# A change to a kernel

A Trainium2 kernel in raw Bass. Each change is traced through the code before it is run; then its result is given, and at the end why.

## The inputs

The reference program's inputs, by name, type and shape:

~~~text
x: float32 [3125, 256]
src: int32 [50000]
dst: int32 [50000]
L0_gnn_W1: float32 [256, 128]
L0_gnn_b1: float32 [128]
L0_gnn_W2: float32 [128, 256]
L0_gnn_b2: float32 [256]
L0_ffn_Wr: float32 [256, 8]
L0_ffn_br: float32 [8]
L0_ffn_W1: float32 [8, 256, 512]
L0_ffn_b1: float32 [8, 512]
L0_ffn_W2: float32 [8, 512, 256]
L0_ffn_b2: float32 [8, 256]
L0_ffn_gamma: float32 [256]
L0_ffn_beta: float32 [256]
L1_gnn_W: float32 [256, 256]
L1_gnn_att_src: float32 [4, 64]
L1_gnn_att_dst: float32 [4, 64]
L1_gnn_bias: float32 [256]
L1_ffn_gate_w: float32 [256, 8]
L1_ffn_gate_b: float32 [8]
L1_ffn_W1: float32 [8, 256, 512]
L1_ffn_b1: float32 [8, 512]
L1_ffn_W2: float32 [8, 512, 256]
L1_ffn_b2: float32 [8, 256]
~~~

## The kernel

This version passes the check below. Parts that the changes do not touch are left out, as marked.

~~~python
from contextlib import ExitStack
import concourse.bass as bass
from concourse import mybir
ALU = mybir.AluOpType
ACT = mybir.ActivationFunctionType
AX = mybir.AxisListType
F32 = mybir.dt.float32
BF16 = mybir.dt.bfloat16
F16 = mybir.dt.float16
I32 = mybir.dt.int32
P = 128
N, D = 3125, 256
E = 50000
HID = 128
NB = -(-N // P)
TAIL = N - (NB - 1) * P
NPAD = NB * P
# ... lines 18 to 24 left out
NE = 8
# ... lines 26 to 41 left out
VG = -(-(N + GU) // P)
# ... lines 43 to 50 left out
CMPW = 8
assert STEPS == ET + VG - 1 and STEPS % (2 * CHK) == 0 and VG * P == CMPW * STEPS and RING % BT == 0
BIG = 1e38
SLOPE = 0.2
TJ = (2 * N + NE * (P - 1)) // P
GRP = 8
# ... lines 57 to 63 stand in the diff
CAP = float(-(-N * 5 // (4 * NE)))
assert NB == NG * GB
UE = 256
UT = -(-E // UE)
UG = 8
GRPS = -(-UT // UG)
VB = -(-(N + GRPS) // P)
# ... lines 71 to 73 left out
HOT = 3
PER = 4 * HOT
WK = -(-(UT + WN) // PER) * PER
KW = NB * WIN
ABLK = NB * P
MEMW = 53200
# ... lines 80 to 85 stand in the diff
    def value(self):
        return self.n if self.i is None else self.i * self.per + self.n
    def mark(self, ins):
        self.n += 1
        return ins.then_inc(self.sem, 1)
    def link(self, ins):
        self.mark(ins)
        self.eng.wait_ge(self.sem, self.value())
    def enter(self, i, per):
        self.i, self.per, self.first = i, per, self.n
# ... lines 96 to 99 left out
def build(nc, a, out):
    with ExitStack() as ctx:
        mem = ctx.enter_context(nc.sbuf_tensor("mem", [P, MEMW], F32))
        place = [0]
        def sb(name, shape, dt=F32, at=None):
            if at is not None:
                place[0] = at
            size = 1
            for n in shape[1:]:
                size *= n
            words = -(-size * mybir.dt.size(dt) // 4)
            ap = mem[0:shape[0], place[0]:place[0] + words]
            place[0] += words
            assert place[0] <= MEMW, (name, place[0])
            if dt != F32:
                ap = ap.bitcast(dt)[:, 0:size]
            names = ["a", "b", "c", "d"][:len(shape) - 1]
            return ap if len(names) == 1 else ap.rearrange("p (" + " ".join(names) + ") -> p " + " ".join(names), **dict(zip(names, shape[1:])))
        def row():
            return -(-place[0] // LINE) * LINE
        def sem(name):
            return ctx.enter_context(nc.semaphore(name))
        units = nc.dram_tensor("units", (UT, UE), I32).ap()
        table3 = nc.dram_tensor("table3", (NPAD, ROW), F32).ap()
        table_d = nc.dram_tensor("table_d", (DUMP + NPAD, HEADS), F32).ap()
        xn_d = nc.dram_tensor("xn_d", (NPAD, XROW), F32).ap()
        eps = sb("eps", [P, 1])
        one = sb("one", [P, 1])
        iotaP = sb("iotaP", [P, 1])
# ... lines 129 to 133 left out
        iotaC = sb("iotaC", [P, P])
# ... lines 135 to 138 left out
        zeros = sb("zeros", [P, KW], BF16, at=place[0] - 2 * HID)
        place[0] += 2 * HID - KW // 2
        RPX = sb("RPX", [P, NB], I32)
        TID = sb("TID", [P, 2, EC], I32)
# ... lines 143 to 155 left out
        base = place[0]
# ... lines 157 to 170 left out
        RG = sb("RG", [P, WK + 2 * LINE], I32, at=row())
        iotaH = sb("iotaH", [P, KW], F16)
        assert place[0] <= second + NB * 3 * HID // 2
        SI2 = sb("SI2", [P, 2, UE], I32, at=base)
        DI2 = sb("DI2", [P, 2, UE], I32)
# ... lines 176 to 179 left out
        SRCI = sb("SRCI", [P, WK, 2], I32)
        SLI = sb("SLI", [P, WK, 2], I32)
# ... lines 182 to 184 left out
        WI = sb("WI", [P, WK], I32)
        iotaV = sb("iotaV", [P, VB * P])
        CMPV = sb("CMPV", [P, 2, VB * P], BF16)
        CMPD = sb("CMPD", [P, 2, NPAD], BF16)
        EL2 = sb("EL2", [P, 2], I32)
        EP2 = sb("EP2", [P, 2], I32)
# ... lines 191 to 196 left out
        tcI = sb("tcI", [P, 2], I32)
        tcS = sb("tcS", [P, 2], I32)
        tcM = sb("tcM", [P, 2], I32)
        tcO = sb("tcO", [P, 2])
        DMC = sb("DMC", [P, 3])
        TDI = sb("TDI", [P, NB], I32)
# ... lines 203 to 208 left out
        ROWS = sb("ROWS", [P, NB, UE], I32)
        LT = sb("LT", [P, GB, UE])
        XL = sb("XL", [P, NB, D])
        XTL = sb("XTL", [P, 2, NPAD])
# ... lines 213 to 221 left out
        X = sb("X", [P, NB, D], at=base)
# ... lines 223 to 225 left out
        IDX = sb("IDX", [P, STEPS], I32)
        DLOC = sb("DLOC", [P, STEPS])
        RG2 = sb("RG2", [P, STEPS], I32, at=row())
# ... lines 229 to 245 left out
        XTF = sb("XTF", [P, NB * ROW])
        XT = XTF[:, 0:2 * NPAD].rearrange("p (k n) -> p k n", k=2)
# ... lines 248 to 252 left out
        ring = sb("ring", [P, RING, ROW], at=ringAt)
# ... lines 254 to 270 left out
        SI = sb("SI", [P, EC, P], I32, at=late)
        DI = sb("DI", [P, EC, P], I32)
        SF = sb("SF", [P, EC, P])
        DF = sb("DF", [P, EC, P])
        S = sb("S", [P, EC, STEPS])
# ... lines 276 to 278 left out
        WIB = sb("WIB", [P, STEPS], I32)
        EPI = sb("EPI", [P, EC], I32)
        ENI = sb("ENI", [P, EC], I32)
        ELI = sb("ELI", [P, EC], I32)
        EPV = sb("EPV", [P, EC], I32)
        EPU = sb("EPU", [P, 1], I32)
# ... lines 285 to 317 left out
        topf = sb("topf", [P, NE])
        sel = sb("sel", [NE, 3])
        gate = sb("gate", [P, 2, NE])
        gbbc = sb("gbbc", [P, NE])
        b1r32 = sb("b1r32", [NE * FC, P])
        CW = sb("CW", [P, NB, NE])
        TRI = sb("TRI", [P, P], BF16)
# ... lines 325 to 331 stand in the diff
        ringf = shared
        ohf = OH[:, :, :, :].rearrange("p h s n -> p (h s n)")
        GT = ringf[:, 0:NB * NE * NE].rearrange("p (b e j) -> p b e j", e=NE, j=NE)
        EQ = ringf[:, NB * NE * NE:2 * NB * NE * NE].rearrange("p (b e j) -> p b e j", e=NE, j=NE)
        o = 2 * NB * NE * NE
        def over(size):
            nonlocal o
            o += size
            return ringf[:, o - size:o]
        RK = over(NB * NE).rearrange("p (b e) -> p b e", e=NE)
        SELB = over(NB * NE // 2).bitcast(BF16)
        TEF = over(TJ)
        TEI = over(TJ).bitcast(I32)
        sizes = over(NE)
        sizesI = over(NE).bitcast(I32)
        ntiles = over(NE)
        upto = over(NE)
        POS = over(NB * 2).rearrange("p (b s) -> p b s", s=2)
        POSI = over(NB * 2).bitcast(I32).rearrange("p (b s) -> p b s", s=2)
        valid = over(1)
        early = TEF[:, 0:NE]
        PAIR = 2 * NB
        iotaF = over(P // 2).bitcast(F16)
        LOI = over(PAIR).bitcast(I32)
        HII = over(PAIR).bitcast(I32)
        LOH = over(PAIR).bitcast(F16).rearrange("p (m e) -> p m e", e=2)
        HIH = over(PAIR).bitcast(F16).rearrange("p (m e) -> p m e", e=2)
        IDXT = over(TJ).bitcast(I32)
# ... lines 360 to 365 stand in the diff
        assert o <= 8192
        HIT = GT.rearrange("p b e j -> p (b e j)")[:, 0:PAIR * TJ // 2].bitcast(BF16).rearrange("p (m n) -> p m n", n=TJ)
        VALS = XTF[:, 0:PAIR * TJ].bitcast(BF16).rearrange("p (m w n) -> p m w n", w=2, n=TJ)
        TOT = GT.rearrange("p b e j -> p (b e j)")[:, 0:NB * NE]
        INCL = GT.rearrange("p b e j -> p (b e j)")[:, NB * NE:2 * NB * NE]
        OFF = GT.rearrange("p b e j -> p (b e j)")[:, 2 * NB * NE:3 * NB * NE]
        SLOT = EQ.rearrange("p b e j -> p (b e j)")[:, 0:NB * NE].rearrange("p (b e) -> p b e", e=NE)
        SLOTM = EQ.rearrange("p b e j -> p (b e j)")[:, NB * NE:2 * NB * NE].rearrange("p (b e) -> p b e", e=NE)
        TCMP = EQ.rearrange("p b e j -> p (b e j)")[:, 2 * NB * NE:2 * NB * NE + TJ * NE].rearrange("p (t e) -> p t e", e=NE)
        W2A = [ohf.rearrange("p (e d) -> p e d", e=NE)] + [hf[:, c * NE * D:(c + 1) * NE * D].rearrange("p (e d) -> p e d", e=NE) for c in range(FC - 1)]
        XST = LOTW[:, 0:XBUF * XROW].rearrange("p (u d) -> p u d", d=XROW)
        XSTT = XTF[:, 768:1280].rearrange("p (u k n) -> p u k n", u=2, k=2)
        HTT = XTF[:, 1280:2304].rearrange("p (u f n) -> p u f n", u=2, f=FC)
        YST = XTF[:, 4864:4864 + YBUF * D].rearrange("p (u d) -> p u d", d=D)
# ... lines 380 to 387 left out
        consts = sem("consts")
# ... lines 389 to 426 left out
        inv_done = sem("inv_done")
        experts_in = sem("experts_in")
        b2_in = sem("b2_in")
        xs_in = [sem(f"xs_in{u}") for u in range(XBUF // 2)]
        tile_t_ps = sem("tile_t_ps")
        tile_x_ready = sem("tile_x_ready")
        first_in = [sem(f"first_in{u}") for u in range(2)]
        tile_h_ps = sem("tile_h_ps")
        tile_h_ready = sem("tile_h_ready")
        tile_y_ps = sem("tile_y_ps")
# ... lines 437 to 443 stand in the diff
        std2_ready = sem("std2_ready")
        ln2_ready = sem("ln2_ready")
        tr2_ready = sem("tr2_ready")
        xt2_ready = sem("xt2_ready")
        h3_ps = sem("h3_ps")
        h3_ready = sem("h3_ready")
# ... lines 450 to 457 left out
        ad_clear = sem("ad_clear")
# ... lines 459 to 519 left out
        def _(sp):
# ... lines 521 to 530 left out
                else:
                    sp.dma_start(XL[:, g * GB:NB - 1, :], a["x"][g * GB * P:(NB - 1) * P, :].rearrange("(b p) d -> p b d", p=P)).then_inc(x_in[g], 16)
                    sp.dma_start(XL[0:TAIL, NB - 1, :], a["x"][(NB - 1) * P:N, :]).then_inc(x_in[g], 16)
            sp.wait_ge(edges_in, 16 * 8)
            sp.dma_start(units[0:P, :], DI2[:, 0, :]).then_inc(units_out, 16)
            sp.dma_start(units[P:UT, :], DI2[0:UT - P, 1, :]).then_inc(units_out, 16)
            sp.wait_ge(window_out, 20)
            clear = (DUMP + NPAD) * HEADS // (P * P)
            sp.dma_start(table_d.rearrange("(p k w) h -> p k (w h)", p=P, k=clear), zeros[:, 0:2 * P].bitcast(F32).unsqueeze(1).broadcast_to([P, clear, P])).then_inc(ad_clear, 16)
            sp.dma_start(out[NPAD:OUTR, :].rearrange("p (k w) -> p k w", k=2), zeros[:, 0:2 * P].bitcast(F32).unsqueeze(1).broadcast_to([P, 2, P])).then_inc(ad_clear, 16)
            sp.wait_ge(picked, VB)
            sp.dma_start(W2[:, :], a["L0_gnn_W2"]).then_inc(w_in, 16)
            sp.dma_start(b2bc[:, :], a["L0_gnn_b2"].partition_broadcast(P)).then_inc(w_in, 16)
            sp.wait_ge(agg_ps, VB + 4)
            for g in range(NG):
                if g < NG - 1:
                    sp.dma_start(X[:, g * GB:(g + 1) * GB, :], a["x"][g * GB * P:(g + 1) * GB * P, :].rearrange("(b p) d -> p b d", p=P)).then_inc(x_in[g], 16)
                else:
                    sp.dma_start(X[:, g * GB:NB - 1, :], a["x"][g * GB * P:(NB - 1) * P, :].rearrange("(b p) d -> p b d", p=P)).then_inc(x_in[g], 16)
                    sp.dma_start(X[0:TAIL, NB - 1, :], a["x"][(NB - 1) * P:N, :]).then_inc(x_in[g], 16)
# ... lines 551 to 580 left out
            taken = [sp.alloc_register(f"taken{k}") for k in range(2)]
            sp.load(taken, topi[0:1, 0:2])
            for k in range(2):
                e = sp.snap(taken[k], min_val=0, max_val=NE - 1)
                sp.dma_start(W1E[:, k, :, :], ff0["W1"].rearrange("e (k p) f -> p e k f", p=P)[:, bass.ds(e, 1), :, :]).then_inc(w_ready[k], 16)
                sp.dma_start(W2E[:, k, :, :], ff0["W2"].rearrange("e (c p) d -> p e c d", p=P)[:, bass.ds(e, 1), :, :]).then_inc(w_ready[k], 16)
# ... lines 587 to 603 left out
            for c in range(len(CH)):
                sp.wait_ge(x_ready, 2 * NG + c + 1)
                if c < len(CH) - 1:
                    sp.dma_start(out[C0[c] * P:(C0[c] + CH[c]) * P, :].rearrange("(b p) d -> p b d", p=P), X[:, C0[c]:C0[c] + CH[c], :]).then_inc(out_in, 16)
                else:
                    sp.dma_start(out[C0[c] * P:N, :], X[0:TAIL, C0[c], :]).then_inc(out_in, 16)
                sp.wait_ge(ln3_ready, c + 1)
                sp.dma_start(xn_d[C0[c] * P:(C0[c] + CH[c]) * P, 0:D].rearrange("(b p) d -> p b d", p=P), XN[:, C0[c]:C0[c] + CH[c], :]).then_inc(xn_out, 16)
            for c in range(1, FC):
                sp.dma_start(W2A[c], ff1["W2"][:, c * P:(c + 1) * P, :].rearrange("e p d -> p e d")).then_inc(experts_in, 16)
            sp.wait_ge(routed, 1)
            sp.dma_start(xn_d[:, D:XROW].rearrange("(b p) e -> p b e", p=P), CW[:, :, :]).then_inc(xn_out, 16)
# ... lines 616 to 622 stand in the diff
            pool.memset(DI2[:, :, :], PADROW).then_inc(pads, 1)
            pool.memset(EP2[:, :], PADROW).then_inc(pads, 1)
            pool.wait_ge(pads, 3)
            pool.memset(EP2[0:1, 0:1], 0).then_inc(pads, 1)
            pool.memset(XL[:, NB - 1, :], 0.0).then_inc(pads, 1)
            pool.iota(iotaC[:, :], [[1, P]], base=0, channel_multiplier=0, allow_small_or_imprecise_dtypes=True).then_inc(consts, 1)
            pool.iota(iotaP[:, :], [[0, 1]], base=0, channel_multiplier=1, allow_small_or_imprecise_dtypes=True).then_inc(consts, 1)
            pool.iota(tc2[:, :], [[P, 2]], base=0, channel_multiplier=1, allow_small_or_imprecise_dtypes=True).then_inc(consts, 1)
            pool.iota(tc2m[:, :], [[P, 2]], base=-1, channel_multiplier=1, allow_small_or_imprecise_dtypes=True).then_inc(consts, 1)
            pool.iota(iotaV[:, :], [[1, VB * P]], base=0, channel_multiplier=0, allow_small_or_imprecise_dtypes=True).then_inc(consts, 1)
            pool.iota(DMC[:, :], [[-P, 3]], base=2 * P + 1, channel_multiplier=1, allow_small_or_imprecise_dtypes=True).then_inc(consts, 1)
            pool.iota(DV[:, :], [[P, NB]], base=0, channel_multiplier=1, allow_small_or_imprecise_dtypes=True).then_inc(consts, 1)
            pool.iota(iotaH[:, :], [[1, KW]], base=0, channel_multiplier=0, allow_small_or_imprecise_dtypes=True).then_inc(consts, 1)
            pool.iota(tcol[:, :], [[P, EC]], base=0, channel_multiplier=1, allow_small_or_imprecise_dtypes=True).then_inc(consts, 1)
            pool.memset(zeros[:, :], 0.0).then_inc(consts, 1)
            pool.memset(eps[:, :], EPS).then_inc(consts, 1)
            pool.memset(one[:, :], 1.0).then_inc(consts, 1)
            pool.memset(ones1[:, :], 1.0).then_inc(consts, 1)
            pool.memset(RP[:, NB:NB + 1], float(UT * UE)).then_inc(consts, 1)
            pool.memset(identX[:, :], 0.0).then_inc(consts, 1)
            pool.memset(identb[:, :], 0.0).then_inc(consts, 1)
            pool.memset(SH1[:, :], 0.0).then_inc(consts, 1)
            pool.memset(SH2[:, :], 0.0).then_inc(consts, 1)
            pool.wait_ge(consts, 18)
            for sq, off, n in ((identX, 1, P + 1), (identb, 0, P), (SH1, -1, P), (SH2, P - 1, P)):
                pool.affine_select(out=sq[:, :], in_=sq[:, :], compare_op=ALU.not_equal, fill=1.0, base=off,
                                   pattern=[[-1, n]], channel_multiplier=1).then_inc(consts, 1)
            pool.wait_ge(units_out, 32)
            pool.wait_ge(units_ready, 2)
            for b in range(NB):
                pool.indirect_dma_start(ROWS[:, b, :], None, units[:, :],
                                        bass.IndirectOffsetOnAxis(ap=TDI[:, b:b + 1], axis=0)).then_inc(row_in[b // GB], 16)
            pool.iota(TID[:, 0, :], [[P, EC]], base=0, channel_multiplier=1).then_inc(gat_consts, 1)
            pool.iota(TID[:, 1, :], [[P, EC]], base=-1, channel_multiplier=1).then_inc(gat_consts, 1)
            pool.iota(DMG[:, :], [[-P, 2]], base=P + 1, channel_multiplier=1, allow_small_or_imprecise_dtypes=True).then_inc(gat_consts, 1)
# ... lines 658 to 663 left out
            for n in range(2):
                for v in range(VB):
                    if n * VB + v >= 2:
                        pool.wait_ge(picked, n * VB + v - 1)
                    if n == 1 and v == 11:
                        pool.wait_ge(agg_ps, VB + 10)
                        pool.memset(SI[:, :, :], 0).then_inc(plan_pads, 1)
                        pool.memset(DI[:, :, :], NPAD - 1).then_inc(plan_pads, 1)
                        pool.memset(EPI[:, :], NPAD - 1).then_inc(plan_pads, 1)
                        pool.memset(ENI[:, :], NPAD - 1).then_inc(plan_pads, 1)
                        pool.memset(EPU[:, :], 1 << 20).then_inc(plan_pads, 1)
                        pool.iota(iotaK[:, :], [[1, STEPS]], base=0, channel_multiplier=0, allow_small_or_imprecise_dtypes=True).then_inc(gat_consts, 1)
# ... lines 676 to 678 left out
                    for j in (1, 2):
                        ins = pool.tensor_scalar(CV[:, (n * VB + v) % 2, j, :], iotaC[:, :], DM[:, j, v:v + 1], None, ALU.is_equal)
                    ins.then_inc(pick_ready, 1)
            pool.wait_ge(picked, 2 * VB)
            pool.wait_ge(o_ps, NB)
            pool.memset(TRI[:, :], 1.0).then_inc(consts, 1)
            pool.memset(ones[:, :], 1.0).then_inc(consts, 1)
            pool.memset(keep[:, :, :], 1.0).then_inc(consts, 1)
            pool.wait_ge(consts, CONSTS + 3)
            pool.memset(keep[:, :, 0:1], 0.0).then_inc(consts, 1)
            pool.affine_select(out=TRI[:, :], in_=TRI[:, :], compare_op=ALU.is_gt, fill=0.0, base=0,
                               pattern=[[1, P]], channel_multiplier=-1).then_inc(consts, 1)
            pool.wait_ge(consts, CONSTS + 5)
            pool.wait_ge(ad_clear, 32)
            for c in range(len(CH)):
                pool.wait_ge(h3_ready, C0[c] + CH[c])
                for b in range(C0[c], C0[c] + CH[c]):
                    pool.indirect_dma_start(table_d[:, :], bass.IndirectOffsetOnAxis(ap=RPX[:, b:b + 1], axis=0), H[:, b, D + HEADS:ROW], None).then_inc(ad_out, 16)
            pool.wait_ge(t_out, 16 * len(CH))
            for c in range(EC):
                pool.indirect_dma_start(ADF[:, c, :], None, table3[:, :],
                                        bass.IndirectOffsetOnAxis(ap=DI[:, c, 0:1], axis=0)).then_inc(first_ad, 16)
            for t in range(ET):
# ... lines 702 to 705 left out
                pool.indirect_dma_start(ring[:, t % RING, :], None, table3[:, :],
                                        bass.IndirectOffsetOnAxis(ap=IDX[:, t:t + 1], axis=0)).then_inc(row_in[t // BT % (RING // BT)], 16)
# ... lines 708 to 710 left out
            for b in range(NB):
                for j in range(2):
                    ins = pool.tensor_scalar(CVA[:, b, j, :], iotaC[:, :], DMV[:, 1 - j, b + j:b + j + 1], None, ALU.is_equal)
# ... lines 714 to 722 left out
                    pool.wait_ge(own_scaled, c + 1)
                    pool.tensor_tensor(rows, rows, biasbc[:, :].unsqueeze(1).broadcast_to([P, n, D]), ALU.add).then_inc(self_done, 1)
            def fetch_rows(j):
                if j >= XBUF:
                    pool.wait_ge(tile_t_ps, j - XBUF + 1)
# ... lines 728 to 739 stand in the diff
                fetch_rows(j)
            pool.wait_ge(inv_done, 2)
            pool.wait_ge(out_in, 16 * len(CH))
            pool.wait_ge(ad_clear, 32)
            for j in range(TJ):
                add_rows(j)
                if j + XBUF < TJ:
                    fetch_rows(j + XBUF)
        @block.scalar
        def _(act):
# ... lines 750 to 755 left out
            act.wait_ge(consts, CONSTS)
# ... lines 757 to 788 left out
            def window_pair(bank, to):
                return (adj[:, to:to + ABLK] if isinstance(to, int) else adj[:, bass.ds(to, ABLK)]).rearrange("p (h v) -> p h v", h=NB)[:, :, 0:2 * WIN].rearrange("p h (w v) -> p h w v", w=2),                     flat[:, bass.ds(bank, 1024)].rearrange("p (w n) -> p w n", w=2)[:, :, 0:KW].rearrange("p w (h v) -> p h w v", h=NB)
            EV = PER // 2
            regs = [act.alloc_register(f"act_w{u}") for u in range(4 * EV)]
            for i in range(WK // PER):
                if i % 2 == 0:
                    n = min(2 * EV, WK // 2 - i * EV)
                    act.load(regs[0:n], RG[64:65, i * EV:i * EV + n])
                    act.load(regs[2 * EV:2 * EV + n], RG[96:97, i * EV:i * EV + n])
                for u in range(EV):
                    bank = act.snap(regs[i % 2 * EV + u], min_val=0, max_val=6 * 512)
                    to = act.snap(regs[(2 + i % 2) * EV + u], min_val=0, max_val=(VB - 1) * ABLK + P - 2 * WIN)
# ... lines 801 to 864 left out
            pool_of = regs + [act.alloc_register(f"act_s{u}") for u in range(4 * CHK - 4 * EV)]
            step_regs = [[pool_of[(2 * i + n) * CHK:(2 * i + n + 1) * CHK] for n in range(2)] for i in range(2)]
            def fetch(q, n):
                row = (34, 96)[n]
                if q < STEPS // CHK:
                    act.load(step_regs[q % 2][n], RG2[row:row + 1, q * CHK:(q + 1) * CHK])
            def take_step(k):
# ... lines 872 to 875 left out
                bank = act.snap(step_regs[q % 2][0][u], min_val=0, max_val=3 * 512)
                to = act.snap(step_regs[q % 2][1][u], min_val=0, max_val=(VG - 1) * ROW)
# ... lines 878 to 880 left out
                act.activation(Uf[:, bass.ds(to, ROW)], flat[:, bass.ds(bank, ROW)], ACT.Copy).then_inc(st_out, 1)
# ... lines 882 to 917 left out
            for c in range(len(CH) + 1):
# ... lines 919 to 926 left out
                if c < len(CH):
                    act.wait_ge(shift_ready, c + 1)
                    for b in range(C0[c], C0[c] + CH[c]):
                        ins = act.activation(XN[:, b, :], X[:, b, :], ACT.Identity, bias=shift[:, b:b + 1], scale=rstd[:, b:b + 1])
# ... lines 931 to 937 left out
            regs = [pool_of[i * GRP:(i + 1) * GRP] for i in range(2)]
            def expert_of(j):
                return act.snap(regs[j // GRP % 2][j % GRP], min_val=0, max_val=NE - 1)
            def fetch_first(j):
                if j % GRP == 0:
                    act.load(regs[j // GRP % 2], TEI[0:1, j:j + GRP])
                act.dma_start(W1T[:, j % 2, :, :], a["L1_ffn_W1"].rearrange("e (k p) f -> p e k f", p=P)[:, bass.ds(expert_of(j), 1), :, :]).then_inc(first_in[j % 2], 16)
            fetch_first(0)
            fetch_first(1)
            for j in range(TJ):
                act.wait_ge(tile_h_ps, j + 1)
                if j + 2 < TJ:
# ... lines 950 to 953 left out
                for f in range(FC):
                    act.activation(HTT[:, j % 2, f, :], ps[:, 2 + j % 2, f * P:(f + 1) * P], ACT.Gelu, bias=biasT[:, bass.ds(e * FC + f, 1)]).then_inc(tile_h_ready, 1)
        @block.tensor
        def _(pe):
            pe.sem_inc(step_ps, 4)
            pe.sem_inc(window_out, 2)
            pe.wait_ge(consts, CONSTS)
# ... lines 961 to 1005 left out
            for bank in (6, 7):
                pe.matmul(ps[:, bank, 0:KW], zeros[:, 0:P], zeros[:, :], start=True, stop=False, skip_group_check=True)
            pe.matmul(ps[:, 0, 0:KW], zeros[:, 0:P], zeros[:, :], start=True, stop=False, skip_group_check=True).then_inc(step_ps, 1)
            regs = [pe.alloc_register(f"pe_w{u}") for u in range(2 * PER)]
            front = 2 * LINE
            pe.load(regs[0:front], RG[0:1, 0:front])
            pe.load(regs[PER:PER + front], RG[32:33, 0:front])
            with pe.Fori(0, WK // PER) as i:
                for m in range(2 * HOT):
# ... lines 1015 to 1017 left out
                    for u in range(2):
                        bank = pe.snap(regs[2 * m + u], min_val=0, max_val=7 * 512)
                        clear = pe.snap(regs[PER + 2 * m + u], min_val=0, max_val=7 * 512)
                        for j in range(2):
                            c = 2 * u + j
                            ins = pe.matmul(flat[:, bass.ds(bank, KW)], OHS[:, h, c, :], KEYS[:, h, c, :], start=False, stop=False, skip_group_check=True)
# ... lines 1024 to 1026 left out
                        pe.matmul(flat[:, bass.ds(clear, KW)], zeros[:, 0:P], zeros[:, :], start=True, stop=False, skip_group_check=True)
                    if m == 0:
                        pe.load(regs[front:PER], RG[0:1, bass.ds(i * PER + front, PER - front)])
                    if m == 1:
                        pe.load(regs[PER + front:2 * PER], RG[32:33, bass.ds(i * PER + front, PER - front)])
                    if m == 3:
                        pe.load(regs[0:front], RG[0:1, bass.ds(i * PER + PER, front)])
                    if m == 4:
                        pe.load(regs[PER:PER + front], RG[32:33, bass.ds(i * PER + PER, front)])
# ... lines 1036 to 1194 left out
            more = [pe.alloc_register(f"pe_s{u}") for u in range(6 * CHK - 2 * PER)]
            pool_of = regs + more
            step_regs = [[pool_of[(3 * i + n) * CHK:(3 * i + n + 1) * CHK] for n in range(3)] for i in range(2)]
            def fetch(q, n):
                row = (0, 32, 33)[n]
                if q < STEPS // CHK:
                    pe.load(step_regs[q % 2][n], RG2[row:row + 1, q * CHK:(q + 1) * CHK])
            def steps(q):
# ... lines 1203 to 1206 left out
                for s in range(CHK):
                    k = q * CHK + s
                    slot = pe.snap(step_regs[q % 2][0][s], min_val=0, max_val=(RING - 1) * ROW)
                    bank = pe.snap(step_regs[q % 2][1][s], min_val=0, max_val=3 * 512)
                    clear = pe.snap(step_regs[q % 2][2][s], min_val=0, max_val=3 * 512)
                    if s % QT == 0:
                        pe.wait_ge(msg_ready, min(k // QT + 1, QUADS))
                    pe.matmul(flat[:, bass.ds(bank, ROW)], OH[:, q % 2, s, :], ringW[:, bass.ds(slot, ROW)], start=False, stop=False, skip_group_check=True).then_inc(st_ps, 1)
# ... lines 1215 to 1218 left out
                    pe.matmul(flat[:, bass.ds(clear, ROW)], zeroG[:, 0:P], zeroG[:, :], start=True, stop=False, skip_group_check=True)
# ... lines 1220 to 1297 left out
            for m in range(PAIR):
# ... lines 1299 to 1301 left out
                ins = pe.matmul(ps[:, 6, 0:2 * TJ], LOT[0:n, m, :], VALS[0:n, m, :, :].rearrange("p w n -> p (w n)"), start=(m == 0), stop=(m == PAIR - 1))
# ... lines 1303 to 1306 left out
            def tile_transpose(j):
                pe.wait_ge(xs_in[j % XBUF // 2], 32 * (j // XBUF + 1))
                if j >= 2:
                    pe.wait_ge(tile_x_ready, j - 1)
                for k in range(2):
                    ins = pe.transpose(ps[:, j % 2, k * P:(k + 1) * P], XST[:, j % XBUF, k * P:(k + 1) * P], ident[:, :])
# ... lines 1313 to 1323 left out
            regs = pool_of[0:GRP]
            def tile_second(j):
                if j % GRP == 0:
                    pe.load(regs, TEI[0:1, j:j + GRP])
                e = pe.snap(regs[j % GRP], min_val=0, max_val=NE - 1)
                pe.wait_ge(tile_h_ready, FC * (j + 1))
                if j >= 2:
                    pe.wait_ge(tile_y_ready, j - 1)
                for c in range(FC):
                    ins = pe.matmul(ps[:, 4 + j % 2, 0:D], HTT[:, j % 2, c, :], W2A[c].rearrange("p e d -> p (e d)")[:, bass.ds(e * D, D)], start=(c == 0), stop=(c == FC - 1))
                ins.then_inc(tile_y_ps, 1)
            tile_transpose(0)
            for j in range(TJ):
                tile_first(j)
                if j + 1 < TJ:
# ... lines 1339 to 1341 left out
            tile_second(TJ - 1)
        @block.vector
        def _(dve):
# ... lines 1345 to 1351 left out
            dve.wait_ge(consts, CONSTS)
# ... lines 1353 to 1357 left out
            ch.link(dve.tensor_scalar(tcO[:, :], tcI[:, :], 0.0, 8192.0, ALU.is_gt, ALU.mult))
# ... lines 1359 to 1361 left out
            for c in range(2):
                ch.mark(dve.tensor_scalar(CMPD[:, c, :], iotaV[:, 0:NPAD], ELD[:, c:c + 1], None, ALU.is_gt))
            ch.mark(dve.tensor_tensor(PV[:, :], EP2[:, :], tcO[:, :], ALU.add))
            dve.wait_ge(dve_op, ch.value())
            dve.nop().then_inc(units_ready, 1)
# ... lines 1367 to 1373 left out
            ch.link(dve.tensor_scalar(TDF[:, :], ps[:, 6, 0:NB], float(UT - 1), None, ALU.min))
# ... lines 1375 to 1385 left out
            dve.nop().then_inc(units_ready, 1)
# ... lines 1387 to 1404 left out
            ch.link(dve.scalar_tensor_tensor(KEYF[:, :, :], WKF[:, :].unsqueeze(2).broadcast_to([P, WK, 2]), -float(WIN),
                                             ps[:, 2:4, 0:WK].rearrange("p j k -> p k j"), ALU.mult, ALU.add))
            dve.nop().then_inc(units_ready, 1)
            ch.mark(dve.tensor_copy(SLO[:, :, :, :], SLI[:, :, :].unsqueeze(3).broadcast_to([P, WK, 2, 2])))
            ch.mark(dve.tensor_scalar(TMPK[:, :, :], KEYF[:, :, :], 0.0, 8192.0, ALU.is_lt, ALU.mult))
            ch.link(dve.tensor_scalar(FARK[:, :, :], KEYF[:, :, :], float(WIN), 8192.0, ALU.is_ge, ALU.mult))
# ... lines 1411 to 1432 left out
            ch.link(dve.scalar_tensor_tensor(RG[r, m], RG[r, m], float(ABLK), WI[r, m], ALU.mult, ALU.add))
            dve.nop().then_inc(units_ready, 1)
            for g in range(NG):
# ... lines 1436 to 1438 left out
                ch.link(dve.tensor_reduce(CNT[:, gs], LT[:, :, :], AX.X, ALU.add))
            ch.link(dve.scalar_tensor_tensor(RP[:, 0:NB], TDF[:, :], float(UE), CNT[:, :], ALU.mult, ALU.add))
            dve.nop().then_inc(deg_ready, 1)
# ... lines 1442 to 1445 left out
            ch.link(dve.scalar_tensor_tensor(CNT[:, :], DV[:, :], float(DUMP), RP[:, 0:NB], ALU.add, ALU.subtract))
# ... lines 1447 to 1467 left out
            dve.nop().then_inc(deg_ready, 1)
            keys = KEYH[:, :, :, :].rearrange("p k j e -> p (k j) e")
            slo = SLO[:, :, :, :].rearrange("p k j e -> p (k j) e")
            with dve.Fori(0, WK // PER) as i:
                for m in range(2 * HOT):
                    h = m % HOT
                    dve.wait_ge(step_ps, i * PER + (2 * m + 1))
                    at = bass.ds(i * (2 * PER) + 4 * m, 4)
                    dve.tensor_tensor(OHS[:, h, :, :].rearrange("p c (n e) -> p c n e", e=2), iotaH[:, 0:P].rearrange("p (n e) -> p n e", e=2).unsqueeze(1).broadcast_to([P, 4, P // 2, 2]),
                                      slo[:, at, :].unsqueeze(2).broadcast_to([P, 4, P // 2, 2]), ALU.is_equal).then_inc(hot_src[h], 1)
                    dve.tensor_tensor(KEYS[:, h, :, :].rearrange("p c (n e) -> p c n e", e=2), iotaH[:, :].rearrange("p (n e) -> p n e", e=2).unsqueeze(1).broadcast_to([P, 4, KW // 2, 2]),
                                      keys[:, at, :].unsqueeze(2).broadcast_to([P, 4, KW // 2, 2]), ALU.is_equal).then_inc(hot_key[h], 1)
            dve.wait_ge(w_in, 32)
            dve.wait_ge(ad_clear, 32)
            def gather_parts(n, v):
# ... lines 1483 to 1485 left out
                dve.tensor_reduce(AGG[:, (n * VB + v) % 2, :], ps[:, (n * VB + v) % 2, 0:3 * HID].rearrange("p (t n) -> p n t", t=3), AX.X, ALU.add).then_inc(agg_sb, 1)
# ... lines 1487 to 1503 left out
            for j in range(1, EC * P // RING + 1):
                ch.link(dve.tensor_scalar(SLT[:, :], tcol[:, :], float(RING * j), float(RING), ALU.is_ge, ALU.mult))
                ch.link(dve.tensor_tensor(SLC[:, :], SLC[:, :], SLT[:, :], ALU.subtract))
            ch.mark(dve.tensor_scalar(SLC[:, :], SLC[:, :], float(ROW), None, ALU.mult))
            ch.link(dve.tensor_scalar(SLT[:, 0:1], iotaP[:, :], 34.0, None, ALU.is_equal))
            ch.mark(dve.scalar_tensor_tensor(endc[:, 2:3], iotaP[:, :], -32.0, SLT[:, 0:1], ALU.add, ALU.add))
            ch.mark(dve.tensor_scalar(endc[:, 3:4], iotaP[:, :], float(TAIL), None, ALU.is_lt))
            ch.mark(dve.tensor_scalar(endc[:, 1:2], iotaP[:, :], float(VG - 1), -BIG, ALU.is_ge, ALU.mult))
            ch.link(dve.tensor_copy(TID[:, 0, 0:1], iotaP[:, :]))
            ch.link(dve.tensor_scalar(TID[:, 0, 0:1], TID[:, 0, 0:1], TU - 1, None, ALU.bitwise_and))
            ch.mark(dve.tensor_scalar(endc[:, 0:1], TID[:, 0, 0:1], float(TU - 1), None, ALU.is_equal))
# ... lines 1515 to 1520 left out
            def finish2(b):
                if b % GB == 0:
                    g = b // GB
                    dve.wait_ge(x_in[g], 64 if g == NG - 1 else 32)
                    xg = X[:, g * GB:(g + 1) * GB, :]
                    ch.link(dve.tensor_tensor(xg, xg, b2bc[:, :].unsqueeze(1).broadcast_to([P, GB, D]), ALU.add))
                dve.wait_ge(o_ps, b + 1)
                dve.scalar_tensor_tensor(X[:, b, :], ps[:, 2 + b % 2, 0:D], dinv[:, b:b + 1], X[:, b, :], ALU.mult, ALU.add).then_inc(o_taken, 1)
            def stats_of(b):
                dve.wait_ge(o_taken, b + 1)
                ch.mark(dve.bn_stats(stats1[:, b, :], X[:, b, :]))
# ... lines 1532 to 1559 left out
            def plan_rows():
                ch.link(dve.tensor_tensor(PV1[:, :], EPU[:, :], iotaP[:, :], ALU.add))
                ch.link(dve.tensor_scalar(PVI[:, :], iotaC[:, 0:CMPW], -float(STEPS), PV1[:, 0:1], ALU.mult, ALU.add))
                ch.link(dve.tensor_scalar(PVN[:, :], PVI[:, :], -1.0, None, ALU.add))
                for marks, at, op in ((CGE, PVI, ALU.is_ge), (CEQ, PVI, ALU.is_equal), (CEN, PVN, ALU.is_equal)):
# ... lines 1565 to 1567 left out
                dve.nop().then_inc(plan_ready, 1)
# ... lines 1569 to 1595 left out
            dve.nop().then_inc(var_ready, 1)
            dve.nop().then_inc(x_ready, NG)
# ... lines 1598 to 1600 left out
            for c in range(len(CH)):
                for b in range(C0[c], C0[c] + CH[c]):
                    ins = dve.tensor_scalar(XN[:, b, :], X[:, b, :], mv1[:, b, 0:1], rstd[:, b:b + 1], ALU.subtract, ALU.mult)
# ... lines 1604 to 1618 left out
            ch.link(dve.tensor_reduce(mean[:, :], msum[:, :, :], AX.X, ALU.add))
            dve.tensor_scalar(mean[:, :], mean[:, :], 1.0 / N, None, ALU.mult).then_inc(mean_ready, 1)
            dve.wait_ge(logits_ps, 1)
            def softmax(n, w):
                ch.link(dve.tensor_reduce(rs[:, 12:13], rt[:, 2 * n, 0:w], AX.X, ALU.max))
# ... lines 1624 to 1629 left out
            ch.link(dve.tensor_scalar(rt[:, 6, :], rt[:, 1, :], float(N), None, ALU.mult))
# ... lines 1631 to 1636 left out
            dve.nop().then_inc(route_done, 1)
            ch.link(dve.tensor_copy(topf[:, :], topi[:, :]))
            softmax(2, 2)
            ch.link(dve.tensor_scalar(sel[:, 0:2], topf[0:NE, 0:2], iotaP[0:NE, 0:1], None, ALU.is_equal))
# ... lines 1641 to 1647 left out
            ch.link(dve.scalar_tensor_tensor(DLOC[:, :], BLK[:, :], -float(P), ps[:, 3, 0:STEPS], ALU.mult, ALU.add))
# ... lines 1649 to 1654 left out
            dve.nop().then_inc(target_ready, 1)
            for g in range(NG):
                xg = X[:, g * GB:(g + 1) * GB, :]
# ... lines 1658 to 1663 left out
            ch.mark(dve.tensor_scalar(RG2[w, :], BLK[w, :], float(ROW), None, ALU.mult))
            dve.wait_ge(dve_op, ch.value())
            dve.nop().then_inc(rg_ready, 1)
            dve.wait_ge(att_in, 64)
            for n in range(2):
                ch.link(dve.tensor_tensor(WA[:, :, :], WG[:, :, 0:D], attbc[:, n:n + 1, :].broadcast_to([P, 2, D]), ALU.mult))
                ch.link(dve.tensor_reduce(WG[:, :, D + n * HEADS:D + (n + 1) * HEADS], WA[:, :, :].rearrange("p k (h c) -> p k h c", c=HC), AX.X, ALU.add))
            dve.nop().then_inc(wg_ready, 1)
# ... lines 1672 to 1683 left out
            for c in range(len(CH)):
# ... lines 1685 to 1700 left out
                ch.link(dve.tensor_tensor(X[:, bs, :], X[:, bs, :], HN[:, bs, :], ALU.add))
                scales(X, blocks, 2 * c + 2)
                for b in blocks:
                    ins = dve.tensor_scalar(XN[:, b, :], X[:, b, :], mv[:, b, 0:1], rstd[:, b:b + 1], ALU.subtract, ALU.mult)
# ... lines 1705 to 1708 left out
            dve.nop().then_inc(x_ready, NG)
# ... lines 1710 to 1721 left out
            dve.nop().then_inc(fill_ready, 1)
            iotaQ = ps[:, 7, 0:P]
            PR = ps[:, 6, BT * HEADS:2 * BT * HEADS].rearrange("p (t h) -> p t h", h=HEADS)
            ch.link(dve.tensor_copy(iotaQ, iotaC[:, :]))
            def hots(q):
                if q >= 2:
                    dve.wait_ge(st_ps, (q - 1) * CHK)
                dve.tensor_tensor(OH[:, q % 2, :, :], iotaQ.unsqueeze(1).broadcast_to([P, CHK, P]),
                                  DLOC[:, q * CHK:(q + 1) * CHK].unsqueeze(2).broadcast_to([P, CHK, P]), ALU.is_equal).then_inc(hot_ready, 1)
# ... lines 1731 to 1772 left out
            def row_maxima(initial):
                for h in range(HEADS):
                    v = ps[0:VG, 4, h * P:(h + 1) * P]
                    ch.mark(dve.tensor_tensor_scan(SV[:, 0, h, :], NFV[:, 0:P], v, initial(0, h), ALU.add, ALU.max))
                    back = ps[0:VG, 4, (h + 1) * P - 1:(h * P - 1 if h else None):-1]
                    ch.mark(dve.tensor_tensor_scan(SV[:, 1, h, ::-1], NFV[:, P:0:-1], back, initial(1, h), ALU.add, ALU.max))
# ... lines 1779 to 1795 left out
            dve.nop().then_inc(small_ready, 1)
# ... lines 1797 to 1801 left out
            def shares():
# ... lines 1803 to 1809 left out
                dve.nop().then_inc(self_in, 1)
# ... lines 1811 to 1822 left out
            def join(c):
# ... lines 1824 to 1841 left out
                dve.scalar_tensor_tensor(X[:, bs, :], hg, 0.0, X[:, bs, :], ALU.max, ALU.add).then_inc(x_ready, 1)
                dve.wait_ge(x_ready, 2 * NG + c + 1)
                blocks = range(C0[c], C0[c] + n)
                for b in blocks:
                    ch.mark(dve.bn_stats(stats[:, b, :], X[:, b, :]))
# ... lines 1847 to 1853 left out
                scale_rows(m)
            shares()
            for c in range(len(CH)):
                join(c)
            shifts(len(CH) - 1)
            dve.wait_ge(ln3_ready, len(CH))
            ch.mark(dve.tensor_copy(iotaF, iotaC[:, :]))
            ch.mark(dve.tensor_scalar(valid, iotaP[:, :], float(TAIL), None, ALU.is_lt))
            ch.mark(dve.tensor_scalar(rowP[:, :], iotaP[:, :], 1.0, None, ALU.add))
            ch.mark(dve.tensor_scalar(dumpP[:, :], iotaP[:, :], float(NPAD + 1), None, ALU.add))
            ch.mark(dve.tensor_scalar(early, iotaC[:, 0:NE], -1.0, float(NE), ALU.mult, ALU.add))
            ch.mark(dve.tensor_copy(rowB.rearrange("p (b s) -> p b s", s=2), iotaC[:, 0:NB].unsqueeze(2).broadcast_to([P, NB, 2])))
            dve.wait_ge(gate_ps, 1)
            ch.link(dve.tensor_tensor(CW[:, :, :], ps[:, 6, 0:NB * NE].rearrange("p (b e) -> p b e", e=NE), gbbc[:, :].unsqueeze(1).broadcast_to([P, NB, NE]), ALU.add))
            ch.link(dve.tensor_reduce(rstd[:, :], CW[:, :, :], AX.X, ALU.max))
            dve.tensor_tensor(CW[:, :, :], CW[:, :, :], rstd[:, :].unsqueeze(2).broadcast_to([P, NB, NE]), ALU.subtract).then_inc(exp_in, 1)
            dve.wait_ge(exp_out, 4)
            ch.link(dve.tensor_reduce(rstd[:, :], CW[:, :, :], AX.X, ALU.add))
            ch.link(dve.reciprocal(rstd[:, :], rstd[:, :]))
            ch.link(dve.tensor_tensor(CW[:, :, :], CW[:, :, :], rstd[:, :].unsqueeze(2).broadcast_to([P, NB, NE]), ALU.mult))
            def best(of, chosen):
                ch.link(dve.tensor_reduce(rstd[:, :], of, AX.X, ALU.max))
                ch.link(dve.tensor_tensor(chosen, of, rstd[:, :].unsqueeze(2).broadcast_to([P, NB, NE]), ALU.is_equal))
                ch.link(dve.tensor_tensor(chosen, chosen, early.unsqueeze(1).broadcast_to([P, NB, NE]), ALU.mult))
                ch.link(dve.tensor_reduce(rstd[:, :], chosen, AX.X, ALU.max))
                ch.link(dve.tensor_tensor(chosen, chosen, rstd[:, :].unsqueeze(2).broadcast_to([P, NB, NE]), ALU.is_equal))
# ... lines 1880 to 1890 left out
            ch.link(dve.tensor_scalar(sizesI, INCL.rearrange("p (e b) -> p e b", **by_e)[:, :, NB - 1], float(P - 1), None, ALU.add))
            ch.link(dve.tensor_scalar(sizesI, sizesI, 7, None, ALU.arith_shift_right))
            ch.link(dve.tensor_copy(ntiles, sizesI))
            ch.link(dve.tensor_tensor_scan(upto, keep[:, :, 1], ntiles, 0.0, ALU.mult, ALU.add))
            ch.link(dve.tensor_tensor(sizes, upto, ntiles, ALU.subtract))
            ch.link(dve.tensor_scalar(sizes, sizes, float(P), None, ALU.mult))
# ... lines 1897 to 1899 left out
            for s, far in ((1, None), (0, FAR)):
# ... lines 1901 to 1904 left out
                ch.link(dve.tensor_reduce(POS[:, :, s], SLOTM, AX.X, ALU.min if far else ALU.max))
# ... lines 1906 to 1912 left out
            for m0 in range(0, PAIR, CUT):
                ms = slice(m0, min(m0 + CUT, PAIR))
                n = ms.stop - m0
                ch.mark(dve.tensor_tensor(LOT[:, ms, :].rearrange("p m (n e) -> p m n e", e=2), iotaF.rearrange("p (n e) -> p n e", e=2).unsqueeze(1).broadcast_to([P, n, P // 2, 2]),
                                          LOH[:, ms, :].unsqueeze(2).broadcast_to([P, n, P // 2, 2]), ALU.is_equal))
                ch.link(dve.tensor_tensor(HIT[:, ms, :].rearrange("p m (n e) -> p m n e", e=2), iotaF[:, 0:TJ].rearrange("p (n e) -> p n e", e=2).unsqueeze(1).broadcast_to([P, n, TJ // 2, 2]),
                                          HIH[:, ms, :].unsqueeze(2).broadcast_to([P, n, TJ // 2, 2]), ALU.is_equal))
                ch.mark(dve.tensor_scalar(VALS[:, ms, 0, :], HIT[:, ms, :], rowP[:, 0:1], None, ALU.mult))
                ch.mark(dve.tensor_tensor(VALS[:, ms, 1, :], HIT[:, ms, :], rowB[:, ms].unsqueeze(2).broadcast_to([P, n, TJ]), ALU.mult))
                dve.wait_ge(dve_op, ch.value())
                dve.nop().then_inc(inv_ready, 1)
            ch.link(dve.tensor_tensor(TCMP, upto.unsqueeze(1).broadcast_to([P, TJ, NE]), iotaC[:, 0:TJ].unsqueeze(2).broadcast_to([P, TJ, NE]), ALU.is_le))
            ch.link(dve.tensor_reduce(TEF, TCMP, AX.X, ALU.add))
# ... lines 1926 to 1944 stand in the diff
                if j == 0:
# ... lines 1946 to 1955 stand in the diff
                    tile_enter(j + 1)
                if j:
                    tile_leave(j - 1)
            tile_leave(TJ - 1)
_INS = ["x", "src", "dst", "L0_gnn_W1", "L0_gnn_b1", "L0_gnn_W2", "L0_gnn_b2", "L0_ffn_Wr", "L0_ffn_br", "L0_ffn_W1", "L0_ffn_b1",
        "L0_ffn_W2", "L0_ffn_b2", "L0_ffn_gamma", "L0_ffn_beta", "L1_gnn_W", "L1_gnn_att_src", "L1_gnn_att_dst", "L1_gnn_bias",
        "L1_ffn_gate_w", "L1_ffn_gate_b", "L1_ffn_W1", "L1_ffn_b1", "L1_ffn_W2", "L1_ffn_b2"]
def kernel(**inputs):
# ... lines 1964 to 1972 left out
    out = nc.dram_tensor("out_dram", (OUTR, D), F32, kind="ExternalOutput").ap()
    build(nc, aps, out)
    return run(nc, [arrays], core_ids=[0]).results[0]["out_dram"][:N]
~~~

## The check

Each version is built for the chip and then run in the instruction-level simulator with its race detector on. The run must end, and the outputs must be finite and agree with the reference within bounds. A version can fail by a data race, a semaphore race, a deadlock, NaN or inf, wrong values, a read of memory that it has not written, or a refusal by the build. The simulator fills memory that was never written with NaN and refuses most reads of bytes that still belong to an earlier tile. The race detector takes semaphore waits and drains, with what follows from them, as order. Queue order serves between TensorE's matmuls and transposes, except in the row-tile case below; on another engine it does not order a compute instruction's write after an earlier compute instruction's read, whatever the distance. It also counts as data races, when nothing orders them, two engines on one PSUM bank and 32-partition quadrant, reads included; two matmuls from different row tiles of one tiling mode into one bank and quadrant; and two Pool instructions in which different Q7 cores both read or both write the same 16 partitions, the cores being counted from each operand's start partition. A wait on an engine's compute instruction covers its earlier compute instructions. Most reads of SBUF or PSUM bytes last written under another tensor's name are refused, padding included.

## Change 1, to the kernel above

~~~diff
--- before.py
+++ after.py
@@ -57,7 +57,8 @@
 CUT = 26
 XBUF = 12
 XROW = D + NE
-YBUF = 4
+YBUF = 3
+PBUF = 4
 OUTR = NPAD + P
 assert TJ % GRP == 0
 FAR = 65536.0
@@ -80,6 +81,8 @@
 LINE = 4
 DONE = WK // 2 + 3
 CONSTS = 22
+def added(j):
+    return 16 * (j // YBUF + 1)
 class Chain:
     def __init__(self, eng, sem):
         self.eng, self.sem, self.n, self.i, self.per = eng, sem, 0, None, 0
@@ -325,7 +328,7 @@
         ones = sb("ones", [P, P], BF16)
         rowP = sb("rowP", [P, 1])
         dumpP = sb("dumpP", [P, 1])
-        PROB = sb("PROB", [P, YBUF, NE])
+        PROB = sb("PROB", [P, PBUF, NE])
         keep = sb("keep", [P, NE, NB])
         xnf = XN[:, :, :].rearrange("p b n -> p (b n)")
         hf = H[:, :, :].rearrange("p b n -> p (b n)")
@@ -360,6 +363,9 @@
         TOKEN = over(TJ)
         NONE = over(TJ)
         OUTI = over(TJ).bitcast(I32)
+        FIRST = over(TJ)
+        OTHER = over(2 * TJ).rearrange("p (n j) -> p n j", n=2)
+        LAND = over(2 * TJ).bitcast(I32).rearrange("p (n j) -> p n j", n=2)
         rowB = over(PAIR)
         LOTW = over(PAIR * P // 2)
         LOT = LOTW.bitcast(BF16).rearrange("p (m n) -> p m n", n=P)
@@ -437,7 +443,7 @@
         tile_y_ready = sem("tile_y_ready")
         prob_ready = sem("prob_ready")
         out_in = sem("out_in")
-        out_added = sem("out_added")
+        out_added = [sem(f"out_added{u}") for u in range(YBUF)]
         att_in = sem("att_in")
         wg_ready = sem("wg_ready")
         var2_ready = sem("var2_ready")
@@ -616,7 +622,8 @@
             sp.wait_ge(xn_out, 16 * (len(CH) + 1))
             sp.dma_start(b2all, ff1["b2"].rearrange("e d -> (e d)").partition_broadcast(P)).then_inc(b2_in, 16)
             sp.wait_ge(out_in, 16 * len(CH))
-            sp.wait_ge(out_added, 16 * TJ)
+            for u in range(YBUF):
+                sp.wait_ge(out_added[u], added(TJ - 1 - (TJ - 1 - u) % YBUF))
         @block.gpsimd
         def _(pool):
             pool.memset(SI2[:, :, :], 0).then_inc(pads, 1)
@@ -728,12 +735,24 @@
                     pool.wait_ge(prob_ready, j - XBUF + 1)
                 pool.indirect_dma_start(XST[:, j % XBUF, :], None, xn_d[:, :],
                                         bass.IndirectOffsetOnAxis(ap=IDXT[:, j:j + 1], axis=0)).then_inc(xs_in[j % XBUF // 2], 16)
+            lands = [[pool.alloc_register(f"pool_l{n}_{u}") for u in range(GRP)] for n in range(YBUF - 1)]
+            count = pool.alloc_register("pool_count")
+            least = pool.alloc_register("pool_least")
             def add_rows(j):
+                if j % GRP == 0:
+                    for n in range(YBUF - 1):
+                        pool.load(lands[n], LAND[0:1, n, j:j + GRP])
+                for n in range(min(YBUF - 1, j)):
+                    back = j - 1 - n
+                    if back < YBUF:
+                        pool.wait_ge(out_added[back], added(back))
+                    else:
+                        pool.reg_alu(count, lands[n][j % GRP], added(back - YBUF), ALU.add)
+                        pool.reg_alu(least, count, added(0), ALU.max)
+                        pool.wait_ge(out_added[back % YBUF], pool.snap(least, min_val=added(0), max_val=added(back)))
                 pool.wait_ge(tile_y_ready, j + 1)
-                if j:
-                    pool.wait_ge(out_added, 16 * j)
                 pool.indirect_dma_start(out[:, :], bass.IndirectOffsetOnAxis(ap=OUTI[:, j:j + 1], axis=0), YST[:, j % YBUF, :], None,
-                                        compute_op=ALU.add).then_inc(out_added, 16)
+                                        compute_op=ALU.add).then_inc(out_added[j % YBUF], 16)
             pool.wait_ge(xn_out, 16 * (len(CH) + 1))
             pool.wait_ge(inv_done, 1)
             for j in range(XBUF):
@@ -1926,19 +1945,25 @@
             ch.mark(dve.tensor_scalar(TEI, TEF, float(NE - 1), None, ALU.min))
             dve.wait_ge(dve_op, ch.value())
             dve.nop().then_inc(routed, 1)
+            ch.link(dve.tensor_tensor(TCMP, TCMP, ntiles.unsqueeze(1).broadcast_to([P, TJ, NE]), ALU.mult))
+            ch.link(dve.tensor_reduce(FIRST, TCMP, AX.X, ALU.add))
+            for n in range(2):
+                ch.mark(dve.scalar_tensor_tensor(OTHER[:, n, :], FIRST, float(n + 1), iotaC[:, 0:TJ], ALU.add, ALU.is_gt))
             dve.wait_ge(inv_ps, 1)
             ch.link(dve.tensor_copy(TEF, ps[:, 6, 0:TJ]))
             ch.link(dve.scalar_tensor_tensor(TOKEN, ps[:, 6, TJ:2 * TJ], float(P), TEF, ALU.mult, ALU.add))
             dve.tensor_scalar(IDXT, TOKEN, -1.0, 0.0, ALU.add, ALU.max).then_inc(inv_done, 1)
             ch.link(dve.tensor_scalar(NONE, TOKEN, 0.0, dumpP[:, 0:1], ALU.is_equal, ALU.mult))
-            dve.scalar_tensor_tensor(OUTI, TOKEN, -1.0, NONE, ALU.add, ALU.add).then_inc(inv_done, 1)
+            ch.mark(dve.tensor_scalar(LAND, OTHER, 16.0, None, ALU.mult))
+            ch.link(dve.scalar_tensor_tensor(OUTI, TOKEN, -1.0, NONE, ALU.add, ALU.add))
+            dve.nop().then_inc(inv_done, 1)
             dve.wait_ge(experts_in, 16 * FC)
             regs = [[dve.alloc_register(f"dve_e{i}_{u}") for u in range(GRP)] for i in range(2)]
             def tile_enter(j):
                 if j % GRP == 0:
                     dve.load(regs[j // GRP % 2], TEI[0:1, j:j + GRP])
                 dve.wait_ge(tile_t_ps, j + 1)
-                dve.tensor_copy(PROB[:, j % YBUF, :], XST[:, j % XBUF, D:XROW]).then_inc(prob_ready, 1)
+                dve.tensor_copy(PROB[:, j % PBUF, :], XST[:, j % XBUF, D:XROW]).then_inc(prob_ready, 1)
                 dve.tensor_copy(XSTT[:, j % 2, :, :].rearrange("p k n -> p (k n)"), ps[:, j % 2, 0:D]).then_inc(tile_x_ready, 1)
             def tile_leave(j):
                 e = dve.snap(regs[j // GRP % 2][j % GRP], min_val=0, max_val=NE - 1)
@@ -1946,10 +1971,10 @@
                     dve.wait_ge(b2_in, 16)
                 dve.wait_ge(tile_y_ps, j + 1)
                 if j >= YBUF:
-                    dve.wait_ge(out_added, 16 * (j - YBUF + 1))
+                    dve.wait_ge(out_added[j % YBUF], added(j - YBUF))
                 ch.link(dve.tensor_tensor(YST[:, j % YBUF, :], ps[:, 4 + j % 2, 0:D], b2all[:, bass.ds(e * D, D)], ALU.add))
                 dve.wait_ge(prob_ready, j + 1)
-                dve.tensor_scalar(YST[:, j % YBUF, :], YST[:, j % YBUF, :], PROB[:, j % YBUF, bass.ds(e, 1)], None, ALU.mult).then_inc(tile_y_ready, 1)
+                dve.tensor_scalar(YST[:, j % YBUF, :], YST[:, j % YBUF, :], PROB[:, j % PBUF, bass.ds(e, 1)], None, ALU.mult).then_inc(tile_y_ready, 1)
             tile_enter(0)
             for j in range(TJ):
                 if j + 1 < TJ:
~~~

### Trace

1. The hunks in order.
- `YBUF` 4 to 3; new `PBUF = 4`.
- New helper `added(j)`, `16 * (j // 3 + 1)`.
- `PROB` is sized by `PBUF`.
- `FIRST`, `OTHER`, `LAND` are carved from `shared` ahead of `rowB` and `LOTW`.
- `out_added` becomes three semaphores.
- The final sp wait covers all three.
- `add_rows` loads `LAND` into Pool registers and waits on the adds of tiles j-1 and j-2 by a computed value. The wait `16 * j` on all earlier adds is gone.
- DVE computes `FIRST`, `OTHER`, `LAND`, and a nop carries the second `inv_done`.
- `tile_enter` and `tile_leave` use `PBUF` and the split semaphores.

2. Constants: NB = 25, NPAD = 3200, TJ = (6250 + 1016) // 128 = 56, OUTR = 3328, PAIR = 50.

Space in `shared` words: GT and EQ 3200, RK 3400, SELB 3500, TEF and TEI 3612, four of 8 give 3644, POS and POSI 3744, valid 3745, iotaF 3809, four of 50 give 4009, IDXT 4065, TOKEN/NONE/OUTI 4233. Then FIRST 4289, OTHER 4401, LAND 4513, rowB 4563, LOTW 3200 more: 7763. `assert o <= 8192` holds. XST needs 12 * 264 = 3168 of LOTW's 3200. YST shrinks and PROB keeps its size.

3. The new DVE operands. Is `TCMP` still whole when multiplied? It sits in EQ at words 400 to 848 of 1600; HIT lies in GT and VALS in XTF, and the last printed access is the `TEF` reduction, which is linked. The multiply by `ntiles` and the reduce into `FIRST` are linked. The two `OTHER` ops are marked, and the next link, `tensor_copy(TEF, ...)`, waits past them before `LAND` reads `OTHER`. `LAND` is marked, then `OUTI` is linked, which covers it, and the nop raises `inv_done` to 2. Pool waits `inv_done` 2 before the first `pool.load(lands[n], LAND[0:1, ...])`. So LAND is written and ordered before its read. Shapes are [P, 56] and [P, 2, 56], all SBUF, with an int32 output of 0 or 16.

4. The YST slots. For j = 3, `dve.wait_ge(out_added[0], added(0))` waits 16, the add of tile 0. For j = 28, slot 1: added(25) = 144, which is nine adds of tiles 1, 4, ..., 25. For j = 55, slot 1: added(52) = 288, eighteen adds. Can two DMAs share one semaphore in flight? Tile j+3's add needs `tile_y_ready` j+4, whose DVE op came after the wait for added(j), so no. The last sp waits: u=0 gives tile 54, 304; u=1 gives tile 55, 304; u=2 gives tile 53, 288. These match the increments.

5. PROB with four slots. `tile_enter(j)` overwrites the slot that `tile_leave(j-4)` read. Between them `tile_leave(j-3)` runs a `ch.link`, a wait on a later DVE instruction that covers the earlier read. Closed.

6. The register waits. For j = 1, `back` = 0 and the wait is 16 on slot 0. For j = 2, tiles 1 and 0 are both waited for. For j = 4, back 3 has count = LAND + added(0), so 16 or 32 on slot 0; back 2 is waited for outright. For j = 28, back 27 has 16 * 9 = 144, or 160 with LAND at 16; added(27) = 160. With LAND at 0 the value is that of tile j-4, already met, so there is no order with tile j-1. The maximum with 16 changes nothing. Registers are loaded every eight tiles, on the same engine that uses them. How `reg_alu` takes its operands is not printed elsewhere; nothing in the lines contradicts its use. No cycle: the add of j waits only on lower tiles, and DVE waits on the add of j-3.

7. When is the wait dropped? `OTHER[n]` is 1 when FIRST + n + 1 > j, meaning tile j-1-n lies before the first tile of j's expert. `TCMP` marks experts with `upto <= j`, and times `ntiles` it sums to that expert's start tile. So a wait is dropped only between tiles of one expert. Do those hit distinct rows of `out`? One expert has each token once. Its empty rows exist only in its last tile, so two real tiles of one expert share no row. Across experts the waits for j-1 and j-2 are full, and j-3 and earlier are covered through `tile_y_ready`. Closed for real tiles.

8. What about tiles past the last expert? TJ is the upper bound, 56. The tiles used number the sum of ceil(count / 128); 6250 assignments need at least 49, and eight experts with half a tile of padding each come to about 53. So tiles such as 53, 54 and 55 are likely empty. For an empty j every `TCMP` is 1, so FIRST = T, the total used.

With T = 53: j = 53 has 54 > 53 and 55 > 53, so it waits for 52 and 51. j = 54 has n=0: 54 > 54 is false, so `LAND` is 0 for back 53. j = 55 has n=0: 54 > 55 false, and n=1: 55 > 55 false. So empty tiles are treated as one more expert and do not wait for each other.

9. Which rows do the empty tiles add to? TOKEN is 0 in every row, so `NONE` is `dumpP` = p + 3201 and OUTI = 0 - 1 + p + 3201 = 3200 + p. Every empty tile adds to the same 128 rows, 3200 to 3327. For j = 54, back 53: count = 0 + added(50) = 272 on slot 2, which tile 50 met. Tile 53 would make it 288. `tile_leave(54)` waits only for tile 51 on slot 0. `tile_y_ready` comes from DVE and says nothing of tile 53's DMA. No `fetch_rows` runs at j = 54. So nothing orders the adds of 53 and 54.

10. Does anything else order them? Both are issued from Pool. The Trainium skill's DMA page states that two DMAs through one queue are not ordered, and that an accumulate beside another access of the same bytes must wait on the earlier semaphore. The removed `pool.wait_ge(out_added, 16 * j)` did that. The rows lie outside `[:N]`, so the returned values stay right, but the accesses are to the same DRAM bytes. A detector that took whole tensors instead of rows would object to same-expert tiles as well.

11. Weighing. Space, slots, LAND's ordering, the final counts and real tiles of one expert all close. The fault left is the pair of unordered accumulating DMAs into the dump rows of `out`. It needs at least two empty tiles, so T of 54 or less; that depends on the routing but is very likely. The forecast is a data race in DRAM, with finite and correct returned rows.

Verdict before the run: it fails with a data race (chance of passing: 24 in 100).

### Result

The version failed with a data race.

~~~text
RaceCondition: Single-core race (core 0)
READ(out_dram) without proper synchronization with prior op WRITE(out_dram) that updates out_added0 to 288, but this READ only waited on out_added0 >= 272. Both are SDMA packets (numbered per (queue, engine) ring, over the whole run, in the order their producers registered them): prior is packet #552 on SWDGE queue 0 (qPoolDynamic) engine 0; current is packet #553 on SWDGE queue 0 (qPoolDynamic) engine 0: same ring (engine 0), but no packet from #552 up to (not including) #553 carries DMB, and a bit on the later packet itself orders nothing before it. Remedy: DMB on the earlier packet (or one  [cut]
Prior Instruction I-2869 :  PL DMACopy out=[dt.float32@out_dram_set:[[256, 3328], [1, 256]]] in=[dt.float32@mem_set+34236:[[53200, 128], [1, 256]], dt.int32@mem_set+25408:[[53200, 128], [1, 1]], R[Pool_last_index_2867]] queue=qPoolDynamic mode=Copy oob_is_err=True cce_op=AluOpType.add single_packet=False ant_dge_precooked=False  update:S[out_added0]+=16
Current Instruction I-2883 :  PL DMACopy out=[dt.float32@out_dram_set:[[256, 3328], [1, 256]]] in=[dt.float32@mem_set+34492:[[53200, 128], [1, 256]], dt.int32@mem_set+25409:[[53200, 128], [1, 1]], R[Pool_last_index_2881]] queue=qPoolDynamic mode=Copy oob_is_err=True cce_op=AluOpType.add single_packet=False ant_dge_precooked=False  update:S[out_added1]+=16
~~~

## Trying a fix

Steps 8 and 9 found it: `out_added0` at 288 is tile 51's add, 272 tile 48's, I-2883 tile 52's add, likely with 51 tiles used. The message is cut at its remedy. `OTHER` must be 1 for every empty tile; `TEF` still marks those by `NE`.

~~~diff
--- before.py
+++ after.py
@@ -1948,4 +1948,6 @@
             ch.link(dve.tensor_tensor(TCMP, TCMP, ntiles.unsqueeze(1).broadcast_to([P, TJ, NE]), ALU.mult))
             ch.link(dve.tensor_reduce(FIRST, TCMP, AX.X, ALU.add))
+            ch.link(dve.tensor_scalar(TEF, TEF, float(NE), float(TJ), ALU.is_equal, ALU.mult))
+            ch.link(dve.tensor_tensor(FIRST, FIRST, TEF, ALU.add))
             for n in range(2):
                 ch.mark(dve.scalar_tensor_tensor(OTHER[:, n, :], FIRST, float(n + 1), iotaC[:, 0:TJ], ALU.add, ALU.is_gt))
~~~

Empty tiles get `FIRST` of at least 56, so both `OTHER` rows are 1 and the Pool waits become `added(back)`, within the snap's bound. Used tiles keep their values. `TEF` is free: its read for `TEI` was waited for, and its next write follows a link. No space is added. The waits look only to lower tiles, so no cycle arises. A later fault hidden behind tile 52 is the remaining risk, and a small one. Chance of passing: 90 in 100.

The patched version passed the check.

The pass bears out the cause; the patched version was not run on a chip. The patch cures the fault: every add of an empty tile now waits for the tile before it, and tiles of one expert still skip. Given up is only the overlap among empty tiles' adds. "`OTHER` must be 1" is too strong: `OTHER[:, 0, :]` would do: where tile j-1 is empty too, Pool has already waited for tile j-2 at j-1, and at the first empty tile both rows were 1 before the patch.

## Why change 1 failed

The Trainium skill's DMA page decides it: an accumulating DMA reads its destination and writes it later, and a read or write after an earlier write is not ordered on one ring, so it must wait for the earlier semaphore. The kernel before had `pool.wait_ge(out_added, 16 * j)`.

On a chip additions could be lost, but only in rows that `[:N]` discards: the returned result would be unharmed (not run).

The trace in hindsight. The forecast was right, and for the real cause. Steps 8 and 9 decided it and hold. Step 9's pair, tiles 53 and 54, is an example for 53 tiles in use; the run met the fault at tiles 51 and 52, on slot 0 instead of slot 2. Step 8's count of tiles in use was an estimate; the message puts it at likely 51. Step 6 left the operands of `reg_alu` open; the build took them and the reported wait has the expected value. Step 10's doubt whether whole tensors are compared is settled by the patched version's pass, where neighbouring tiles of one expert still skip the wait.

To carry over. When a wait between accumulating DMAs is made conditional on the rows being disjoint, check the padding too: entirely empty tiles may fall into one group and add to one shared dump block.
